# A change to a kernel

A Trainium2 kernel in Tile. Each change is traced through the code before it is run; then its result is given, and at the end why.

## The inputs

From the reference program:

~~~python
kernel_name = 'mk_prb_d1_jaxref_r8_2b400a'
_drawn_inputs = setup_inputs
def setup_inputs(seed: int=0):
    np.random.seed(seed)
    _w = jnp.asarray
    def _L0_attn_setup():
        import jax, jax.numpy as jnp
        import numpy as np
        B, S, D, H, F = (4, 1024, 128, 16, 64)
        DK = D // H
        EPS = 1e-06
        def _heads(x, W, b):
            y = jnp.einsum('bsd,de->bse', x, W) + b
            return y.reshape(x.shape[0], x.shape[1], H, DK).transpose(0, 2, 1, 3)
        key = jax.random.key(seed)
        ks = jax.random.split(key, 6)
        scale = 1.0 / np.sqrt(D)
        x = jax.random.normal(ks[0], (B, S, D), dtype=jnp.float32)
        Wq = jax.random.normal(ks[1], (D, D), dtype=jnp.float32) * scale
        Wk = jax.random.normal(ks[2], (D, D), dtype=jnp.float32) * scale
        Wv = jax.random.normal(ks[3], (D, D), dtype=jnp.float32) * scale
        Wo = jax.random.normal(ks[4], (D, D), dtype=jnp.float32) * scale
        rw = jax.random.normal(ks[5], (H, DK, F), dtype=jnp.float32) / np.sqrt(DK)
        zb = jnp.zeros((D,), dtype=jnp.float32)
        return {'x': x, 'Wq': Wq, 'bq': zb, 'Wk': Wk, 'bk': zb, 'Wv': Wv, 'bv': zb, 'Wo': Wo, 'bo': zb, 'rw': rw}
    _L0_attn_in = _L0_attn_setup()
    def _L0_ffn_setup():
        import jax, jax.numpy as jnp
        import numpy as np
        E, H, I = (8, 128, 512)
        B, S = (4, 256)
        key = jax.random.key(seed)
        k0, k1, k2, k3 = jax.random.split(key, 4)
        s = 0.02
        return {'hidden_states': jax.random.normal(k0, (B, S, H), dtype=jnp.float32), 'w1': jax.random.normal(k1, (E, H, I), dtype=jnp.float32) * s, 'b1': jnp.zeros((E, I), dtype=jnp.float32), 'w2': jax.random.normal(k2, (E, I, H), dtype=jnp.float32) * s, 'b2': jnp.zeros((E, H), dtype=jnp.float32), 'wr': jax.random.normal(k3, (H, E), dtype=jnp.float32) * s, 'br': jnp.zeros((E,), dtype=jnp.float32)}
    _L0_ffn_in = _L0_ffn_setup()
    _d = {'L0_attn_x': _L0_attn_in['x'], 'L0_attn_Wq': _L0_attn_in['Wq'], 'L0_attn_bq': _L0_attn_in['bq'], 'L0_attn_Wk': _L0_attn_in['Wk'], 'L0_attn_bk': _L0_attn_in['bk'], 'L0_attn_Wv': _L0_attn_in['Wv'], 'L0_attn_bv': _L0_attn_in['bv'], 'L0_attn_Wo': _L0_attn_in['Wo'], 'L0_attn_bo': _L0_attn_in['bo'], 'L0_attn_rw': _L0_attn_in['rw'], 'L0_ffn_w1': _L0_ffn_in['w1'], 'L0_ffn_b1': _L0_ffn_in['b1'], 'L0_ffn_w2': _L0_ffn_in['w2'], 'L0_ffn_b2': _L0_ffn_in['b2'], 'L0_ffn_wr': _L0_ffn_in['wr'], 'L0_ffn_br': _L0_ffn_in['br']}
    _x0 = _d['L0_attn_x']
    _d['L0_attn_x'] = jax.random.normal(jax.random.fold_in(jax.random.key(seed), 1), (16, 256, 128), dtype=_x0.dtype)
    del _x0
    return _d
def setup_inputs(seed=0):
    import zlib
    import numpy as np
    out = dict(_drawn_inputs(seed))
    spreads = {'L0_attn_bq': (0.0, 0.8),
     'L0_attn_bk': (0.0, 0.8),
     'L0_attn_bv': (0.0, 0.1),
     'L0_attn_bo': (0.0, 0.1),
     'L0_ffn_b1': (0.0, 0.636),
     'L0_ffn_b2': (0.0, 0.1),
     'L0_ffn_br': (0.0, 0.1)}
    factors = {}
    for name, (base, spread) in spreads.items():
        noise = np.random.default_rng([zlib.crc32(name.encode()), seed]).standard_normal(out[name].shape)
        drawn = base * np.exp(spread * noise) if base else spread * noise
        out[name] = jnp.asarray(drawn.astype(out[name].dtype))
    for name, factor in factors.items():
        out[name] = (out[name] * factor).astype(out[name].dtype)
    return out
~~~

## The kernel

This version passes the check below.

~~~python
from contextlib import ExitStack
import concourse.bass as bass
import concourse.tile as tile
from concourse import mybir
from concourse._compat import with_exitstack
from concourse.masks import make_identity, make_upper_triangular
F32 = mybir.dt.float32
I32 = mybir.dt.int32
AF = mybir.ActivationFunctionType
ALU = mybir.AluOpType
AX = mybir.AxisListType
PSUM = bass.MemoryType.PSUM
DRAM = bass.MemoryType.DRAM
P = 128
B, S, D = 16, 256, 128
NTOK = B * S
NT = NTOK // P
H, DK, F = 16, 8, 64
HF = H * F
NPAIR = H // 2
Q = 32
KW = P + 1
E, I = 8, 512
NC = I // P
NSLOT = NT + E - 1
W1O, W2O, B1O, B2O = 0, I, 2 * I, 2 * I + NC
WROW = B2O + D
EPS = 1e-6
LN_EPS = 1e-5
CHUNK_B = 4
NCHUNK = B // CHUNK_B
CT = 2 * CHUNK_B
XG = 3
FFN_FROM, FFN_TO = 7, 12
_COLS = {}
_n = 0
for _k, _w in [
    ("wv", D), ("wr", E), ("bv", D), ("br", E), ("bo", D),
    ("wq", D), ("wk", D), ("bq", 1), ("bk", 1), ("rwf", 2 * P), ("wo", D),
]:
    _COLS[_k] = (_n, _n + _w)
    _n += _w
CW = _n
CW0 = _COLS["bo"][1]
@with_exitstack
def attn_plus_top1_moe(ctx: ExitStack, tc: tile.TileContext, x, cpack, wpack, out):
    nc = tc.nc
    const = ctx.enter_context(tc.tile_pool(name="const", bufs=1))
    route = ctx.enter_context(tc.tile_pool(name="route", bufs=1))
    wpool = ctx.enter_context(tc.tile_pool(name="wpool", bufs=4))
    norm = ctx.enter_context(tc.tile_pool(name="norm", bufs=4))
    work = ctx.enter_context(tc.tile_pool(name="work", bufs=2))
    work3 = ctx.enter_context(tc.tile_pool(name="work3", bufs=3))
    dram = ctx.enter_context(tc.tile_pool(name="dram", bufs=1, space=DRAM))
    ps_f = ctx.enter_context(tc.tile_pool(name="ps_f", bufs=4, space=PSUM))
    ps_sm = ctx.enter_context(tc.tile_pool(name="ps_sm", bufs=3, space=PSUM))
    ps_h = ctx.enter_context(tc.tile_pool(name="ps_h", bufs=1, space=PSUM))
    x_v = x.rearrange("b (p j) d -> p b j d", j=2)
    out_v = out.rearrange("b (p j) d -> p b j d", j=2)
    xc = []
    for c in range(NCHUNK):
        t = const.tile([P, CHUNK_B, 2, D], F32, name=f"x_{c}")
        step = 2 if c == 0 else CHUNK_B
        for i in range(0, CHUNK_B, step):
            b0 = c * CHUNK_B + i
            nc.sync.dma_start(out=t[:, i : i + step], in_=x_v[:, b0 : b0 + step])
        xc.append(t)
    cw0 = const.tile([P, CW0], F32, name="cw0")
    nc.scalar.dma_start(out=cw0, in_=cpack[:, :CW0])
    cw1 = const.tile([P, CW - CW0], F32, name="cw1")
    nc.scalar.dma_start(out=cw1, in_=cpack[:, CW0:])
    def cst(k):
        a, z = _COLS[k]
        return cw0[:, a:z] if z <= CW0 else cw1[:, a - CW0 : z - CW0]
    wvr = cw0[:, : D + E]
    bv_bc, br_bc, bo_bc = cst("bv"), cst("br"), cst("bo")
    ident = const.tile([P, P], F32, name="ident")
    make_identity(nc, ident)
    tri = const.tile([P, P], F32, name="tri")
    make_upper_triangular(nc, tri, val=1.0, diag=True)
    ones = const.tile([P, P], F32, name="ones")
    nc.gpsimd.memset(ones, 1.0)
    zeros = const.tile([P, P], F32, name="zeros")
    nc.vector.memset(zeros, 0.0)
    iota_i = const.tile([P, NSLOT], I32, name="iota_i")
    nc.gpsimd.iota(iota_i, pattern=[[1, NSLOT]], base=0, channel_multiplier=0)
    iota_f = const.tile([P, NSLOT], F32, name="iota_f")
    nc.vector.tensor_copy(iota_f, iota_i)
    pid_i = const.tile([P, 1], I32, name="pid_i")
    nc.gpsimd.iota(pid_i, pattern=[[1, 1]], base=0, channel_multiplier=1)
    pid_f = const.tile([P, 1], F32, name="pid_f")
    nc.vector.tensor_copy(pid_f, pid_i)
    hid_i = const.tile([P, 1], I32, name="hid_i")
    nc.vector.tensor_scalar(hid_i, pid_i, 3, 1, ALU.logical_shift_right, ALU.bitwise_and)
    hid_f = const.tile([P, 1], F32, name="hid_f")
    nc.vector.tensor_copy(hid_f, hid_i)
    hmask = const.tile([P, P], F32, name="hmask")
    nc.vector.tensor_scalar(hmask[:, :F], hid_f.to_broadcast([P, F]), 0.0, None, ALU.is_equal)
    nc.vector.tensor_scalar(hmask[:, F:], hid_f.to_broadcast([P, F]), 1.0, None, ALU.is_equal)
    xs = dram.tile([NSLOT * P, D], F32, name="xs")
    ys = dram.tile([NSLOT * P, D], F32, name="ys")
    filled = nc.sync.dma_start(
        out=xs.rearrange("(p t) d -> p t d", p=P),
        in_=zeros.unsqueeze(1).to_broadcast([P, NSLOT, D]),
    )
    kps = []
    for i in range(2):
        t = const.tile([P, 2, NPAIR, KW], F32, name=f"kp_{i}")
        nc.gpsimd.memset(t[:, :, :, P:], EPS)
        kps.append(t)
    xn, xnT, vaug = [], [], []
    lg = route.tile([P, NT, E], F32, name="lg")
    for c in range(NCHUNK):
        xf = xc[c].rearrange("p b j d -> p (b j) d")
        st = norm.tile([P, CHUNK_B, 6], F32, name="st")
        for i in range(CHUNK_B):
            nc.vector.bn_stats(st[:, i, :], xc[c][:, i].rearrange("p j d -> p d j"))
        st3 = st.rearrange("p b (j s) -> p (b j) s", s=3)
        var = norm.tile([P, CT], F32, name="var")
        nc.vector.tensor_scalar(var, st3[:, :, 2], 1.0 / D, LN_EPS, ALU.mult, ALU.add)
        sd = norm.tile([P, CT], F32, name="sd")
        nc.scalar.activation(sd, var, AF.Sqrt)
        rs = norm.tile([P, CT], F32, name="rs")
        nc.vector.reciprocal(rs, sd)
        nc.vector.tensor_mul(rs, rs, var)
        nc.vector.tensor_add(sd, sd, rs)
        nc.vector.tensor_scalar_mul(sd, sd, 0.5)
        rstd = norm.tile([P, CT], F32, name="rstd")
        nc.vector.reciprocal(rstd, sd)
        nmr = norm.tile([P, CT], F32, name="nmr")
        nc.vector.scalar_tensor_tensor(nmr, st3[:, :, 1], -1.0, rstd, ALU.mult, ALU.mult)
        xn_c = const.tile([P, CT, D], F32, name=f"xn_{c}")
        xnT_c = const.tile([P, CT, P], F32, name=f"xnT_{c}")
        va_c = const.tile([P, CT, NPAIR, Q], F32, name=f"va_{c}")
        nc.gpsimd.memset(va_c[:, :, :, Q // 2 :], 1.0)
        for i in range(CT):
            nc.scalar.activation(
                xn_c[:, i, :], xf[:, i, :], AF.Identity, bias=nmr[:, i : i + 1], scale=rstd[:, i : i + 1]
            )
        for g in range(CT // 4):
            pt = ps_sm.tile([P, 4, P], F32, tag="sm", name="pt")
            for i in range(4):
                nc.tensor.transpose(pt[:, i, :], xn_c[:, 4 * g + i, :], ident)
            nc.scalar.copy(xnT_c[:, 4 * g : 4 * g + 4, :], pt)
        for g in range(CT // 2):
            pv = ps_f.tile([P, 2, D + E], F32, tag="f", name="pv")
            for i in range(2):
                nc.tensor.matmul(pv[:, i, :], xnT_c[:, 2 * g + i, :], wvr, start=True, stop=True)
            i0 = c * CT + 2 * g
            nc.vector.tensor_add(
                lg[:, i0 : i0 + 2, :], pv[:, :, D:], br_bc.unsqueeze(1).to_broadcast([P, 2, E])
            )
            nc.vector.tensor_add(
                va_c[:, 2 * g : 2 * g + 2, :, : Q // 2],
                pv[:, :, :D].rearrange("p t (h d) -> p t h d", d=Q // 2),
                bv_bc.rearrange("p (h d) -> p h d", d=Q // 2).unsqueeze(1).to_broadcast([P, 2, NPAIR, Q // 2]),
            )
        xn.append(xn_c)
        xnT.append(xnT_c)
        vaug.append(va_c)
    def bc_e(a):
        return a.unsqueeze(2).to_broadcast([P, NT, E])
    m1 = route.tile([P, NT], F32, name="m1")
    nc.vector.tensor_reduce(m1, lg, AX.X, ALU.max)
    oh = route.tile([P, NT, E], F32, name="oh")
    nc.vector.tensor_tensor(oh, lg, bc_e(m1), ALU.is_equal)
    rank = route.tile([P, E], F32, name="rank")
    nc.vector.tensor_scalar(rank, iota_f[:, :E], -1.0, float(E), ALU.mult, ALU.add)
    nc.vector.tensor_mul(oh, oh, rank.unsqueeze(1).to_broadcast([P, NT, E]))
    first = route.tile([P, NT], F32, name="first")
    nc.vector.tensor_reduce(first, oh, AX.X, ALU.max)
    nc.vector.tensor_tensor(oh, oh, bc_e(first), ALU.is_equal)
    ohf = oh.rearrange("p t e -> p (t e)")
    pref_ps = ps_sm.tile([P, NT, E], F32, tag="sm", name="pref_ps")
    nc.tensor.matmul(pref_ps.rearrange("p t e -> p (t e)"), tri, ohf, start=True, stop=True)
    tot_ps = ps_sm.tile([P, NT, E], F32, tag="sm", name="tot_ps")
    nc.tensor.matmul(tot_ps.rearrange("p t e -> p (t e)"), ones, ohf, start=True, stop=True)
    tot = route.tile([P, E, NT], F32, name="tot")
    nc.vector.tensor_copy(tot, tot_ps.rearrange("p t e -> p e t"))
    one_et = route.tile([P, E * NT], F32, name="one_et")
    nc.vector.memset(one_et, 1.0)
    run = route.tile([P, E, NT], F32, name="run")
    nc.vector.tensor_tensor_scan(
        run.rearrange("p e t -> p (e t)"), one_et, tot.rearrange("p e t -> p (e t)"), 0.0, ALU.mult, ALU.add
    )
    cnt = route.tile([P, E], F32, name="cnt")
    nc.vector.tensor_reduce(cnt, tot, AX.X, ALU.add)
    gt = route.tile([P, E, NT], F32, name="gt")
    edge = route.tile([P, NT], F32, name="edge")
    nc.vector.tensor_scalar_mul(edge, iota_f[:, :NT], float(P))
    nc.vector.tensor_tensor(
        gt,
        cnt.unsqueeze(2).to_broadcast([P, E, NT]),
        edge.unsqueeze(1).to_broadcast([P, E, NT]),
        ALU.is_gt,
    )
    ntile = route.tile([P, E], F32, name="ntile")
    nc.vector.tensor_reduce(ntile, gt, AX.X, ALU.add)
    cum = route.tile([P, E], F32, name="cum")
    nc.vector.tensor_tensor_scan(cum, one_et[:, :E], ntile, 0.0, ALU.mult, ALU.add)
    off = route.tile([P, E], F32, name="off")
    nc.vector.tensor_sub(off, cum, ntile)
    nc.vector.tensor_scalar(off, off, float(P), -1.0, ALU.mult, ALU.add)
    nc.vector.tensor_sub(off, off, run[:, :, NT - 1])
    nc.vector.tensor_add(off, off, cnt)
    nc.vector.tensor_sub(run, run, tot)
    nc.vector.tensor_add(run, run, off.unsqueeze(2).to_broadcast([P, E, NT]))
    slot = route.tile([P, NT, E], F32, name="slot")
    nc.vector.tensor_add(slot, pref_ps, run.rearrange("p e t -> p t e"))
    nc.vector.tensor_mul(slot, slot, oh)
    dest_f = route.tile([P, NT], F32, name="dest_f")
    nc.vector.tensor_reduce(dest_f, slot, AX.X, ALU.add)
    dest = route.tile([P, NT], I32, name="dest")
    routed = nc.vector.tensor_copy(dest, dest_f)
    le = route.tile([P, NSLOT, E], F32, name="le")
    nc.vector.tensor_tensor(
        le,
        cum.unsqueeze(1).to_broadcast([P, NSLOT, E]),
        iota_f.unsqueeze(2).to_broadcast([P, NSLOT, E]),
        ALU.is_le,
    )
    exp_f = route.tile([P, NSLOT], F32, name="exp_f")
    nc.vector.tensor_reduce(exp_f, le, AX.X, ALU.add)
    nc.vector.tensor_scalar(exp_f, exp_f, float(E - 1), float(P), ALU.min, ALU.mult)
    nc.vector.tensor_scalar(exp_f, exp_f, pid_f, None, ALU.add)
    wrow = route.tile([P, NSLOT], I32, name="wrow")
    nc.vector.tensor_copy(wrow, exp_f)
    def after(ins, earlier, why):
        tc.add_manual_dep(
            ins.ins,
            earlier.ins.name,
            mybir.DependencyInfo(mybir.DependencyClass.Sync, mybir.DependencyReason.DATA),
            reason=why,
        )
    scattered = []
    for i in range(NT):
        ins = nc.gpsimd.indirect_dma_start(
            out=xs[:, :],
            out_offset=bass.IndirectOffsetOnAxis(ap=dest[:, i : i + 1], axis=0),
            in_=xn[i // CT][:, i % CT, :],
            in_offset=None,
        )
        tc.declare_no_dep(ins.ins, group="slots", reason="the rows of one token each")
        tc.add_to_no_dep_group("slots", ins.ins)
        after(ins, filled, "zeros first")
        scattered.append(ins)
    lg2 = route.tile([P, NT, E], F32, name="lg2")
    nc.vector.scalar_tensor_tensor(lg2, oh, -3.0e38, lg, ALU.mult, ALU.add)
    gate = route.tile([P, NT], F32, name="gate")
    nc.vector.tensor_reduce(gate, lg2, AX.X, ALU.max)
    nc.vector.tensor_sub(gate, gate, m1)
    nc.scalar.activation(gate, gate, AF.Exp)
    nc.vector.tensor_scalar_add(gate, gate, 1.0)
    nc.vector.reciprocal(gate, gate)
    proj, feats = {}, {}
    def project(k):
        c, i0 = 4 * k // CT, 4 * k % CT
        rhs = xnT[c][:, i0 : i0 + 4, :].rearrange("p t k -> p (t k)")
        res = []
        for w, bias, name in (("wk", "bk", "kT"), ("wq", "bq", "qT")):
            pp = ps_sm.tile([P, 512], F32, tag="sm", name="pp")
            nc.tensor.matmul(pp, cst(w), rhs, start=True, stop=True)
            t = work.tile([P, 4, P], F32, name=name)
            nc.scalar.activation(t.rearrange("p t k -> p (t k)"), pp, AF.Identity, bias=cst(bias))
            res.append(t)
        proj[k] = res
    def key_features(b):
        kT = proj[b // 2][0]
        kp = kps[b % 2]
        pk = [ps_f.tile([P, 2, 2 * P], F32, tag="f", name="pk") for _ in range(4)]
        for t in range(2):
            for g in range(4):
                rows = slice(Q * g, Q * g + Q)
                nc.tensor.matmul(
                    pk[g][:, t, :], kT[rows, 2 * (b % 2) + t, :], cst("rwf")[rows], start=True, stop=True
                )
        for g in range(4):
            nc.scalar.activation(
                kp[:, :, 2 * g : 2 * g + 2, :P], pk[g].rearrange("p t (j f) -> p t j f", f=P), AF.Relu
            )
    def query_features(k, i):
        qT = proj[k][1].rearrange("p t k -> p (t k)")
        if i == 0:
            feats[k] = work.tile([P, NPAIR, 4 * P], F32, name="qpT")
        pq = [ps_f.tile([P, 512], F32, tag="f", name="pq") for _ in range(4)]
        for u in range(2):
            cols = slice(u * S, (u + 1) * S)
            for g in range(4):
                rows = slice(Q * g, Q * g + Q)
                nc.tensor.matmul(
                    pq[g][:, cols],
                    cst("rwf")[rows, i * P : (i + 1) * P],
                    qT[rows, cols],
                    start=True,
                    stop=True,
                )
        for g in range(4):
            nc.vector.tensor_scalar(feats[k][:, 2 * g + i, :], pq[g], 0.0, EPS, ALU.max, ALU.add)
    state = {}
    def keys_values(b):
        c, bl = b // CHUNK_B, b % CHUNK_B
        kp = kps[b % 2]
        pkv = ps_sm.tile([P, 2, KW], F32, tag="sm", name="pkv")
        for r in range(2):
            for t in range(2):
                for q in range(4):
                    j = 4 * r + q
                    nc.tensor.matmul(
                        pkv[Q * q : Q * q + Q, r, :],
                        vaug[c][:, 2 * bl + t, j, :],
                        kp[:, t, j, :],
                        start=(t == 0),
                        stop=(t == 1),
                    )
        kvm = work.tile([P, 2, P], F32, name="kvm")
        for r in range(2):
            nc.vector.scalar_tensor_tensor(
                kvm[:, r, :], pkv[:, r, :P], pkv[:, r, P:], hmask, ALU.add, ALU.mult
            )
        state[b] = kvm
    def transpose_kv(b):
        kvm = state[b]
        pt = ps_sm.tile([P, 2, P], F32, tag="sm", name="pt_kv")
        for r in range(2):
            nc.tensor.transpose(pt[:, r, :], kvm[:, r, :], ident)
        nd = work.tile([P, 2, 4, Q], F32, name="nd")
        nc.scalar.copy(nd.rearrange("p r q c -> p r (q c)"), pt)
        state[b] = nd
    def attend(b):
        nd = state[b]
        qpT = feats[b // 2]
        cols = slice((b % 2) * S, (b % 2 + 1) * S)
        pa = ps_sm.tile([P, 2, S], F32, tag="sm", name="pa")
        for r in range(2):
            for q in range(4):
                nc.tensor.matmul(
                    pa[Q * q : Q * q + Q, r, :], nd[:, r, q, :], qpT[:, 4 * r + q, cols], start=True, stop=True
                )
        at = work.tile([P, 2, S // Q, 2, 2, DK], F32, name="at")
        nc.vector.transpose(at.rearrange("p r b a h d -> p (r b a h d)"), pa.rearrange("p r s -> p (r s)"))
        den = work.tile([P, 2, S // Q, 2], F32, name="den")
        nc.vector.tensor_scalar_add(den, at[:, :, :, 1, :, 0], EPS)
        nc.vector.reciprocal(den, den)
        att = work.tile([P, S // Q, 2, 2, DK], F32, name="att")
        for r in range(2):
            nc.vector.tensor_mul(
                att[:, :, r], at[:, r, :, 0], den[:, r].unsqueeze(3).to_broadcast([P, S // Q, 2, DK])
            )
        attT = work.tile([P, 2, P], F32, name="attT")
        nc.vector.transpose(attT.rearrange("p t k -> p (t k)"), att.rearrange("p b r h d -> p (b r h d)"))
        state[b] = attT
    def output(b):
        c, bl = b // CHUNK_B, b % CHUNK_B
        attT = state.pop(b)
        pw = ps_sm.tile([P, 2, D], F32, tag="sm", name="pw")
        for t in range(2):
            nc.tensor.matmul(pw[:, t, :], attT[:, t, :], cst("wo"), start=True, stop=True)
        nc.vector.tensor_add(xc[c][:, bl], pw, xc[c][:, bl])
    def add_bias(c):
        xf = xc[c].rearrange("p b j d -> p (b j) d")
        ins = nc.vector.tensor_add(xf, xf, bo_bc.unsqueeze(1).to_broadcast([P, CT, D]))
        tc.add_manual_dep(
            ins.ins,
            routed.ins.name,
            mybir.DependencyInfo(mybir.DependencyClass.NoSync, mybir.DependencyReason.DATA),
            reason="behind the routing",
        )
    def combine(b):
        c, bl = b // CHUNK_B, b % CHUNK_B
        yg = work3.tile([P, 2, D], F32, name="yg")
        res = work3.tile([P, 2, D], F32, name="res")
        for t in range(2):
            i = 2 * b + t
            nc.gpsimd.indirect_dma_start(
                out=yg[:, t, :],
                out_offset=None,
                in_=ys[:, :],
                in_offset=bass.IndirectOffsetOnAxis(ap=dest[:, i : i + 1], axis=0),
            )
            nc.vector.scalar_tensor_tensor(
                res[:, t, :], yg[:, t, :], gate[:, i : i + 1], xc[c][:, bl, t, :], ALU.mult, ALU.add
            )
        nc.sync.dma_start(out=out_v[:, b], in_=res)
    fs = {}
    def ffn_in(s):
        if s % XG == 0:
            xg = work3.tile([P, XG, D], F32, name="xg")
            ins = nc.sync.dma_start(
                out=xg, in_=xs[s * P : (s + XG) * P, :].rearrange("(t p) d -> p t d", p=P)
            )
            for sc in scattered:
                after(ins, sc, "all tokens in their slots")
            fs["xg"] = xg
        w = wpool.tile([P, WROW], F32, name="w")
        nc.gpsimd.indirect_dma_start(
            out=w,
            out_offset=None,
            in_=wpack[:, :],
            in_offset=bass.IndirectOffsetOnAxis(ap=wrow[:, s : s + 1], axis=0),
        )
        pt = ps_sm.tile([P, P], F32, tag="sm", name="pt_x")
        nc.tensor.transpose(pt, fs["xg"][:, s % XG, :], ident)
        xT = work3.tile([P, P], F32, name="xT")
        nc.vector.tensor_copy(xT, pt)
        fs[s] = (w, xT)
    def ffn_up(s):
        w, xT = fs[s]
        ph = ps_h.tile([P, NC, P], F32, tag="h", name="ph")
        hT = work3.tile([P, NC, P], F32, name="hT")
        for i in range(NC):
            nc.tensor.matmul(ph[:, i, :], w[:, W1O + i * P : W1O + (i + 1) * P], xT, start=True, stop=True)
        for i in range(NC):
            nc.scalar.activation(hT[:, i, :], ph[:, i, :], AF.Gelu, bias=w[:, B1O + i : B1O + i + 1])
        fs[s] = (w, hT)
    def ffn_down(s):
        w, hT = fs.pop(s)
        py = ps_sm.tile([P, D], F32, tag="sm", name="py")
        for i in range(NC):
            nc.tensor.matmul(
                py, hT[:, i, :], w[:, W2O + i * P : W2O + (i + 1) * P], start=(i == 0), stop=(i == NC - 1)
            )
        y = work3.tile([P, D], F32, name="y")
        nc.vector.tensor_add(y, py, w[:, B2O:])
        nc.sync.dma_start(out=ys[s * P : (s + 1) * P, :], in_=y)
    def ffn_step(s):
        if s < NSLOT:
            yield lambda: ffn_in(s)
        if 0 <= s - 1 < NSLOT:
            yield lambda: ffn_up(s - 1)
        if 0 <= s - 2 < NSLOT:
            yield lambda: ffn_down(s - 2)
    def attn_step(b):
        k = b // 2
        if b < B:
            yield lambda: key_features(b)
        if 0 <= b - 1 < B:
            yield lambda: keys_values(b - 1)
        if b < B:
            yield lambda: query_features(k, b % 2)
        if 0 <= b - 2 < B:
            yield lambda: attend(b - 2)
        if 0 <= b - 1 < B:
            yield lambda: transpose_kv(b - 1)
        if b % 4 == 0 and b < B:
            yield lambda: add_bias(b // CHUNK_B)
        if b % 2 == 1 and k + 1 < B // 2:
            yield lambda: project(k + 1)
        if 0 <= b - 3 < B:
            yield lambda: output(b - 3)
    project(0)
    ffn_units = [u for s in range(NSLOT + 2) for u in ffn_step(s)]
    n_ffn = 0
    combined = 0
    for b in range(B + 3):
        units = list(attn_step(b))
        share = 0.0
        if b >= FFN_FROM:
            left = max(1, FFN_TO - b)
            share = (len(ffn_units) - n_ffn) / left / len(units)
        due = 0.0
        for u in units:
            u()
            due += share
            while due >= 1.0 and n_ffn < len(ffn_units):
                ffn_units[n_ffn]()
                n_ffn += 1
                due -= 1.0
        if b >= FFN_TO:
            while n_ffn < len(ffn_units):
                ffn_units[n_ffn]()
                n_ffn += 1
            while combined <= b - 4 and combined < 4 * (b - FFN_TO + 1):
                combine(combined)
                combined += 1
    while combined < B:
        combine(combined)
        combined += 1
def kernel(**inputs):
    import numpy as np
    import concourse.bacc as bacc
    from concourse.bass_utils import run_bass_kernel_spmd
    def a(n):
        return np.asarray(inputs[n])
    rw = a("L0_attn_rw")
    cpack = np.zeros((P, CW), dtype=np.float32)
    def put(k, v):
        cpack[:, _COLS[k][0] : _COLS[k][1]] = v
    for k, n in (("wv", "attn_Wv"), ("wq", "attn_Wq"), ("wk", "attn_Wk"), ("wr", "ffn_wr")):
        put(k, a(f"L0_{n}"))
    put("wo", a("L0_attn_Wo").reshape(2, 4, 2 * DK, D).transpose(1, 0, 2, 3).reshape(D, D))
    for k, n in (("bv", "attn_bv"), ("bo", "attn_bo"), ("br", "ffn_br")):
        put(k, a(f"L0_{n}")[None, :])
    for k, n in (("bq", "attn_bq"), ("bk", "attn_bk")):
        put(k, a(f"L0_{n}")[:, None])
    for h in range(H):
        rows = slice(h * DK, (h + 1) * DK)
        cf = _COLS["rwf"][0] + (h % 4) * F
        cpack[rows, cf : cf + F] = rw[h]
    arrays = {"x": np.ascontiguousarray(a("L0_attn_x")), "cpack": cpack}
    w1 = np.asarray(inputs["L0_ffn_w1"])
    w2 = np.asarray(inputs["L0_ffn_w2"]).reshape(E, NC, P, D).transpose(0, 2, 1, 3).reshape(E, P, NC * D)
    b1 = np.asarray(inputs["L0_ffn_b1"]).reshape(E, NC, P).transpose(0, 2, 1)
    b2 = np.broadcast_to(np.asarray(inputs["L0_ffn_b2"])[:, None, :], (E, P, D))
    arrays["wpack"] = np.ascontiguousarray(np.concatenate([w1, w2, b1, b2], axis=2).reshape(E * P, WROW))
    nc = bacc.Bacc("TRN2", target_bir_lowering=False, num_devices=1)
    fed, args = {}, []
    for n, v in arrays.items():
        fed[f"in_{n}_dram"] = v
        args.append(nc.dram_tensor(f"in_{n}_dram", v.shape, mybir.dt.from_np(v.dtype), kind="ExternalInput").ap())
    out = nc.dram_tensor("out_dram", (B, S, D), F32, kind="ExternalOutput").ap()
    with tile.TileContext(nc) as tc:
        attn_plus_top1_moe(tc, *args, out)
    r = run_bass_kernel_spmd(nc, [fed], core_ids=[0])
    return r.results[0]["out_dram"]
~~~

## The check

Each version is built for the chip and then run in the instruction-level simulator with its race detector on. The run must end, and the outputs must be finite and agree with the reference within bounds. A version can fail by a data race, a semaphore race, a deadlock, NaN or inf, wrong values, a read of memory that it has not written, or a refusal by the build. The simulator fills memory that was never written with NaN and refuses most reads of bytes that still belong to an earlier tile. Tile gives a tile its slot at its first write; tiles of one tag take their slots in the order in which the code first writes them, while other ready work may be reordered; a deadlock over slots is found when the kernel is built.

## Change 1, to the kernel above

~~~diff
--- before.py
+++ after.py
@@ -30,8 +30,9 @@
 CHUNK_B = 4
 NCHUNK = B // CHUNK_B
 CT = 2 * CHUNK_B
-XG = 3
-FFN_FROM, FFN_TO = 7, 12
+NONE = NTOK
+AHEAD = 3
+FFN_FROM, FFN_TO = 4, 15
 _COLS = {}
 _n = 0
 for _k, _w in [
@@ -47,8 +48,10 @@
     nc = tc.nc
     const = ctx.enter_context(tc.tile_pool(name="const", bufs=1))
     route = ctx.enter_context(tc.tile_pool(name="route", bufs=1))
-    wpool = ctx.enter_context(tc.tile_pool(name="wpool", bufs=4))
+    wpool = ctx.enter_context(tc.tile_pool(name="wpool", bufs=AHEAD + 2))
+    xpool = ctx.enter_context(tc.tile_pool(name="xpool", bufs=AHEAD + 2))
     norm = ctx.enter_context(tc.tile_pool(name="norm", bufs=4))
+    xnp = ctx.enter_context(tc.tile_pool(name="xnp", bufs=2))
     work = ctx.enter_context(tc.tile_pool(name="work", bufs=2))
     work3 = ctx.enter_context(tc.tile_pool(name="work3", bufs=3))
     dram = ctx.enter_context(tc.tile_pool(name="dram", bufs=1, space=DRAM))
@@ -80,16 +83,20 @@
     make_upper_triangular(nc, tri, val=1.0, diag=True)
     ones = const.tile([P, P], F32, name="ones")
     nc.gpsimd.memset(ones, 1.0)
-    zeros = const.tile([P, P], F32, name="zeros")
+    zeros = const.tile([1, P], F32, name="zeros")
     nc.vector.memset(zeros, 0.0)
-    iota_i = const.tile([P, NSLOT], I32, name="iota_i")
-    nc.gpsimd.iota(iota_i, pattern=[[1, NSLOT]], base=0, channel_multiplier=0)
-    iota_f = const.tile([P, NSLOT], F32, name="iota_f")
+    iota_i = const.tile([P, P], I32, name="iota_i")
+    nc.gpsimd.iota(iota_i, pattern=[[1, P]], base=0, channel_multiplier=0)
+    iota_f = const.tile([P, P], F32, name="iota_f")
     nc.vector.tensor_copy(iota_f, iota_i)
     pid_i = const.tile([P, 1], I32, name="pid_i")
     nc.gpsimd.iota(pid_i, pattern=[[1, 1]], base=0, channel_multiplier=1)
     pid_f = const.tile([P, 1], F32, name="pid_f")
     nc.vector.tensor_copy(pid_f, pid_i)
+    tok_i = const.tile([P, NT], I32, name="tok_i")
+    nc.gpsimd.iota(tok_i, pattern=[[S, B], [1, 2]], base=-NONE, channel_multiplier=2)
+    tok_f = const.tile([P, NT], F32, name="tok_f")
+    nc.vector.tensor_copy(tok_f, tok_i)
     hid_i = const.tile([P, 1], I32, name="hid_i")
     nc.vector.tensor_scalar(hid_i, pid_i, 3, 1, ALU.logical_shift_right, ALU.bitwise_and)
     hid_f = const.tile([P, 1], F32, name="hid_f")
@@ -97,20 +104,19 @@
     hmask = const.tile([P, P], F32, name="hmask")
     nc.vector.tensor_scalar(hmask[:, :F], hid_f.to_broadcast([P, F]), 0.0, None, ALU.is_equal)
     nc.vector.tensor_scalar(hmask[:, F:], hid_f.to_broadcast([P, F]), 1.0, None, ALU.is_equal)
-    xs = dram.tile([NSLOT * P, D], F32, name="xs")
-    ys = dram.tile([NSLOT * P, D], F32, name="ys")
-    filled = nc.sync.dma_start(
-        out=xs.rearrange("(p t) d -> p t d", p=P),
-        in_=zeros.unsqueeze(1).to_broadcast([P, NSLOT, D]),
-    )
+    xd = dram.tile([NTOK + 1, D], F32, name="xd")
+    yd = dram.tile([NTOK + 1, D], F32, name="yd")
+    xd_v = xd[:NTOK].rearrange("(b p j) d -> p b j d", p=P, j=2)
+    yd_v = yd[:NTOK].rearrange("(b p j) d -> p b j d", p=P, j=2)
     kps = []
     for i in range(2):
         t = const.tile([P, 2, NPAIR, KW], F32, name=f"kp_{i}")
         nc.gpsimd.memset(t[:, :, :, P:], EPS)
         kps.append(t)
-    xn, xnT, vaug = [], [], []
+    xnT, vaug = [], []
     lg = route.tile([P, NT, E], F32, name="lg")
-    for c in range(NCHUNK):
+    nc.sync.dma_start(out=xd[NTOK:], in_=zeros)
+    def layernorm(c):
         xf = xc[c].rearrange("p b j d -> p (b j) d")
         st = norm.tile([P, CHUNK_B, 6], F32, name="st")
         for i in range(CHUNK_B):
@@ -129,14 +135,17 @@
         nc.vector.reciprocal(rstd, sd)
         nmr = norm.tile([P, CT], F32, name="nmr")
         nc.vector.scalar_tensor_tensor(nmr, st3[:, :, 1], -1.0, rstd, ALU.mult, ALU.mult)
-        xn_c = const.tile([P, CT, D], F32, name=f"xn_{c}")
-        xnT_c = const.tile([P, CT, P], F32, name=f"xnT_{c}")
+        xn_c = xnp.tile([P, CT, D], F32, tag="xn", name="xn")
+        xnT_c = xnp.tile([P, CT, P], F32, tag="xnT", name="xnT", bufs=3)
         va_c = const.tile([P, CT, NPAIR, Q], F32, name=f"va_{c}")
         nc.gpsimd.memset(va_c[:, :, :, Q // 2 :], 1.0)
         for i in range(CT):
             nc.scalar.activation(
                 xn_c[:, i, :], xf[:, i, :], AF.Identity, bias=nmr[:, i : i + 1], scale=rstd[:, i : i + 1]
             )
+        nc.sync.dma_start(
+            out=xd_v[:, c * CHUNK_B : (c + 1) * CHUNK_B], in_=xn_c.rearrange("p (b j) d -> p b j d", j=2)
+        )
         for g in range(CT // 4):
             pt = ps_sm.tile([P, 4, P], F32, tag="sm", name="pt")
             for i in range(4):
@@ -155,103 +164,121 @@
                 pv[:, :, :D].rearrange("p t (h d) -> p t h d", d=Q // 2),
                 bv_bc.rearrange("p (h d) -> p h d", d=Q // 2).unsqueeze(1).to_broadcast([P, 2, NPAIR, Q // 2]),
             )
-        xn.append(xn_c)
         xnT.append(xnT_c)
         vaug.append(va_c)
-    def bc_e(a):
-        return a.unsqueeze(2).to_broadcast([P, NT, E])
-    m1 = route.tile([P, NT], F32, name="m1")
-    nc.vector.tensor_reduce(m1, lg, AX.X, ALU.max)
-    oh = route.tile([P, NT, E], F32, name="oh")
-    nc.vector.tensor_tensor(oh, lg, bc_e(m1), ALU.is_equal)
-    rank = route.tile([P, E], F32, name="rank")
-    nc.vector.tensor_scalar(rank, iota_f[:, :E], -1.0, float(E), ALU.mult, ALU.add)
-    nc.vector.tensor_mul(oh, oh, rank.unsqueeze(1).to_broadcast([P, NT, E]))
-    first = route.tile([P, NT], F32, name="first")
-    nc.vector.tensor_reduce(first, oh, AX.X, ALU.max)
-    nc.vector.tensor_tensor(oh, oh, bc_e(first), ALU.is_equal)
-    ohf = oh.rearrange("p t e -> p (t e)")
-    pref_ps = ps_sm.tile([P, NT, E], F32, tag="sm", name="pref_ps")
-    nc.tensor.matmul(pref_ps.rearrange("p t e -> p (t e)"), tri, ohf, start=True, stop=True)
-    tot_ps = ps_sm.tile([P, NT, E], F32, tag="sm", name="tot_ps")
-    nc.tensor.matmul(tot_ps.rearrange("p t e -> p (t e)"), ones, ohf, start=True, stop=True)
-    tot = route.tile([P, E, NT], F32, name="tot")
-    nc.vector.tensor_copy(tot, tot_ps.rearrange("p t e -> p e t"))
-    one_et = route.tile([P, E * NT], F32, name="one_et")
-    nc.vector.memset(one_et, 1.0)
-    run = route.tile([P, E, NT], F32, name="run")
-    nc.vector.tensor_tensor_scan(
-        run.rearrange("p e t -> p (e t)"), one_et, tot.rearrange("p e t -> p (e t)"), 0.0, ALU.mult, ALU.add
-    )
-    cnt = route.tile([P, E], F32, name="cnt")
-    nc.vector.tensor_reduce(cnt, tot, AX.X, ALU.add)
-    gt = route.tile([P, E, NT], F32, name="gt")
-    edge = route.tile([P, NT], F32, name="edge")
-    nc.vector.tensor_scalar_mul(edge, iota_f[:, :NT], float(P))
-    nc.vector.tensor_tensor(
-        gt,
-        cnt.unsqueeze(2).to_broadcast([P, E, NT]),
-        edge.unsqueeze(1).to_broadcast([P, E, NT]),
-        ALU.is_gt,
-    )
-    ntile = route.tile([P, E], F32, name="ntile")
-    nc.vector.tensor_reduce(ntile, gt, AX.X, ALU.add)
-    cum = route.tile([P, E], F32, name="cum")
-    nc.vector.tensor_tensor_scan(cum, one_et[:, :E], ntile, 0.0, ALU.mult, ALU.add)
-    off = route.tile([P, E], F32, name="off")
-    nc.vector.tensor_sub(off, cum, ntile)
-    nc.vector.tensor_scalar(off, off, float(P), -1.0, ALU.mult, ALU.add)
-    nc.vector.tensor_sub(off, off, run[:, :, NT - 1])
-    nc.vector.tensor_add(off, off, cnt)
-    nc.vector.tensor_sub(run, run, tot)
-    nc.vector.tensor_add(run, run, off.unsqueeze(2).to_broadcast([P, E, NT]))
-    slot = route.tile([P, NT, E], F32, name="slot")
-    nc.vector.tensor_add(slot, pref_ps, run.rearrange("p e t -> p t e"))
-    nc.vector.tensor_mul(slot, slot, oh)
-    dest_f = route.tile([P, NT], F32, name="dest_f")
-    nc.vector.tensor_reduce(dest_f, slot, AX.X, ALU.add)
-    dest = route.tile([P, NT], I32, name="dest")
-    routed = nc.vector.tensor_copy(dest, dest_f)
-    le = route.tile([P, NSLOT, E], F32, name="le")
-    nc.vector.tensor_tensor(
-        le,
-        cum.unsqueeze(1).to_broadcast([P, NSLOT, E]),
-        iota_f.unsqueeze(2).to_broadcast([P, NSLOT, E]),
-        ALU.is_le,
-    )
-    exp_f = route.tile([P, NSLOT], F32, name="exp_f")
-    nc.vector.tensor_reduce(exp_f, le, AX.X, ALU.add)
-    nc.vector.tensor_scalar(exp_f, exp_f, float(E - 1), float(P), ALU.min, ALU.mult)
-    nc.vector.tensor_scalar(exp_f, exp_f, pid_f, None, ALU.add)
-    wrow = route.tile([P, NSLOT], I32, name="wrow")
-    nc.vector.tensor_copy(wrow, exp_f)
-    def after(ins, earlier, why):
+    rt = {}
+    def routing():
+        def bc_e(a):
+            return a.unsqueeze(2).to_broadcast([P, NT, E])
+        m1 = route.tile([P, NT], F32, name="m1")
+        nc.vector.tensor_reduce(m1, lg, AX.X, ALU.max)
+        oh = route.tile([P, NT, E], F32, name="oh")
+        nc.vector.tensor_tensor(oh, lg, bc_e(m1), ALU.is_equal)
+        rank = route.tile([P, E], F32, name="rank")
+        nc.vector.tensor_scalar(rank, iota_f[:, :E], -1.0, float(E), ALU.mult, ALU.add)
+        nc.vector.tensor_mul(oh, oh, rank.unsqueeze(1).to_broadcast([P, NT, E]))
+        first = route.tile([P, NT], F32, name="first")
+        nc.vector.tensor_reduce(first, oh, AX.X, ALU.max)
+        nc.vector.tensor_tensor(oh, oh, bc_e(first), ALU.is_equal)
+        ohf = oh.rearrange("p t e -> p (t e)")
+        pref_ps = ps_sm.tile([P, NT, E], F32, tag="sm", name="pref_ps")
+        nc.tensor.matmul(pref_ps.rearrange("p t e -> p (t e)"), tri, ohf, start=True, stop=True)
+        tot_ps = ps_sm.tile([P, NT, E], F32, tag="sm", name="tot_ps")
+        nc.tensor.matmul(tot_ps.rearrange("p t e -> p (t e)"), ones, ohf, start=True, stop=True)
+        tot = route.tile([P, E, NT], F32, name="tot")
+        nc.vector.tensor_copy(tot, tot_ps.rearrange("p t e -> p e t"))
+        one_et = route.tile([P, E * NT], F32, name="one_et")
+        nc.vector.memset(one_et, 1.0)
+        run = route.tile([P, E, NT], F32, name="run")
+        nc.vector.tensor_tensor_scan(
+            run.rearrange("p e t -> p (e t)"), one_et, tot.rearrange("p e t -> p (e t)"), 0.0, ALU.mult, ALU.add
+        )
+        cnt = route.tile([P, E], F32, name="cnt")
+        nc.vector.tensor_reduce(cnt, tot, AX.X, ALU.add)
+        gt = route.tile([P, E, NT], F32, name="gt")
+        edge = route.tile([P, NT], F32, name="edge")
+        nc.vector.tensor_scalar_mul(edge, iota_f[:, :NT], float(P))
+        nc.vector.tensor_tensor(
+            gt,
+            cnt.unsqueeze(2).to_broadcast([P, E, NT]),
+            edge.unsqueeze(1).to_broadcast([P, E, NT]),
+            ALU.is_gt,
+        )
+        ntile = route.tile([P, E], F32, name="ntile")
+        nc.vector.tensor_reduce(ntile, gt, AX.X, ALU.add)
+        cum = route.tile([P, E], F32, name="cum")
+        nc.vector.tensor_tensor_scan(cum, one_et[:, :E], ntile, 0.0, ALU.mult, ALU.add)
+        off = route.tile([P, E], F32, name="off")
+        nc.vector.tensor_sub(off, cum, ntile)
+        nc.vector.tensor_scalar(off, off, float(P), -1.0, ALU.mult, ALU.add)
+        nc.vector.tensor_sub(off, off, run[:, :, NT - 1])
+        nc.vector.tensor_add(off, off, cnt)
+        nc.vector.tensor_sub(run, run, tot)
+        nc.vector.tensor_add(run, run, off.unsqueeze(2).to_broadcast([P, E, NT]))
+        slot = route.tile([P, NT, E], F32, name="slot")
+        nc.vector.tensor_add(slot, pref_ps, run.rearrange("p e t -> p t e"))
+        nc.vector.tensor_mul(slot, slot, oh)
+        dest_f = route.tile([P, NT], F32, name="dest_f")
+        nc.vector.tensor_reduce(dest_f, slot, AX.X, ALU.add)
+        dest = route.tile([P, NT], I32, name="dest")
+        nc.vector.tensor_copy(dest, dest_f)
+        lo_i = route.tile([P, NT], I32, name="lo_i")
+        nc.vector.tensor_scalar(lo_i, dest, P - 1, None, ALU.bitwise_and)
+        hi_i = route.tile([P, NT], I32, name="hi_i")
+        nc.vector.tensor_scalar(hi_i, dest, 7, None, ALU.logical_shift_right)
+        lo_f = route.tile([P, NT], F32, name="lo_f")
+        nc.vector.tensor_copy(lo_f, lo_i)
+        hi_f = route.tile([P, NT], F32, name="hi_f")
+        nc.vector.tensor_copy(hi_f, hi_i)
+        high = route.tile([P, NT, NSLOT], F32, name="high")
+        nc.vector.tensor_tensor(
+            high,
+            iota_f[:, :NSLOT].unsqueeze(1).to_broadcast([P, NT, NSLOT]),
+            hi_f.unsqueeze(2).to_broadcast([P, NT, NSLOT]),
+            ALU.is_equal,
+        )
+        nc.vector.tensor_mul(high, high, tok_f.unsqueeze(2).to_broadcast([P, NT, NSLOT]))
+        ps_tok = ps_sm.tile([P, NSLOT], F32, tag="sm", name="ps_tok")
+        for g in range(NT // CT):
+            tiles = slice(g * CT, (g + 1) * CT)
+            low = xnp.tile([P, CT, P], F32, tag="xn", name="low")
+            nc.vector.tensor_tensor(
+                low,
+                iota_f.unsqueeze(1).to_broadcast([P, CT, P]),
+                lo_f[:, tiles].unsqueeze(2).to_broadcast([P, CT, P]),
+                ALU.is_equal,
+            )
+            for i in range(g * CT, (g + 1) * CT):
+                nc.tensor.matmul(ps_tok, low[:, i % CT, :], high[:, i, :], start=(i == 0), stop=(i == NT - 1))
+        token = route.tile([P, NSLOT], I32, name="token")
+        routed = nc.vector.tensor_scalar_add(token, ps_tok, float(NONE))
+        le = route.tile([1, NSLOT, E], F32, name="le")
+        nc.vector.tensor_tensor(
+            le,
+            cum[:1].unsqueeze(1).to_broadcast([1, NSLOT, E]),
+            iota_f[:1, :NSLOT].unsqueeze(2).to_broadcast([1, NSLOT, E]),
+            ALU.is_le,
+        )
+        exp_f = route.tile([1, NSLOT], F32, name="exp_f")
+        nc.vector.tensor_reduce(exp_f, le, AX.X, ALU.add)
+        expert = route.tile([1, NSLOT], I32, name="expert")
+        nc.vector.tensor_scalar_min(expert, exp_f, float(E - 1))
+        lg2 = route.tile([P, NT, E], F32, name="lg2")
+        nc.vector.scalar_tensor_tensor(lg2, oh, -3.0e38, lg, ALU.mult, ALU.add)
+        gate = route.tile([P, NT], F32, name="gate")
+        nc.vector.tensor_reduce(gate, lg2, AX.X, ALU.max)
+        nc.vector.tensor_sub(gate, gate, m1)
+        nc.scalar.activation(gate, gate, AF.Exp)
+        nc.vector.tensor_scalar_add(gate, gate, 1.0)
+        nc.vector.reciprocal(gate, gate)
+        rt.update(token=token, expert=expert, gate=gate, routed=routed)
+    def after(ins, earlier, why, kind=mybir.DependencyClass.Sync):
         tc.add_manual_dep(
             ins.ins,
             earlier.ins.name,
-            mybir.DependencyInfo(mybir.DependencyClass.Sync, mybir.DependencyReason.DATA),
+            mybir.DependencyInfo(kind, mybir.DependencyReason.DATA),
             reason=why,
         )
-    scattered = []
-    for i in range(NT):
-        ins = nc.gpsimd.indirect_dma_start(
-            out=xs[:, :],
-            out_offset=bass.IndirectOffsetOnAxis(ap=dest[:, i : i + 1], axis=0),
-            in_=xn[i // CT][:, i % CT, :],
-            in_offset=None,
-        )
-        tc.declare_no_dep(ins.ins, group="slots", reason="the rows of one token each")
-        tc.add_to_no_dep_group("slots", ins.ins)
-        after(ins, filled, "zeros first")
-        scattered.append(ins)
-    lg2 = route.tile([P, NT, E], F32, name="lg2")
-    nc.vector.scalar_tensor_tensor(lg2, oh, -3.0e38, lg, ALU.mult, ALU.add)
-    gate = route.tile([P, NT], F32, name="gate")
-    nc.vector.tensor_reduce(gate, lg2, AX.X, ALU.max)
-    nc.vector.tensor_sub(gate, gate, m1)
-    nc.scalar.activation(gate, gate, AF.Exp)
-    nc.vector.tensor_scalar_add(gate, gate, 1.0)
-    nc.vector.reciprocal(gate, gate)
     proj, feats = {}, {}
     def project(k):
         c, i0 = 4 * k // CT, 4 * k % CT
@@ -359,47 +386,40 @@
     def add_bias(c):
         xf = xc[c].rearrange("p b j d -> p (b j) d")
         ins = nc.vector.tensor_add(xf, xf, bo_bc.unsqueeze(1).to_broadcast([P, CT, D]))
-        tc.add_manual_dep(
-            ins.ins,
-            routed.ins.name,
-            mybir.DependencyInfo(mybir.DependencyClass.NoSync, mybir.DependencyReason.DATA),
-            reason="behind the routing",
-        )
+        after(ins, rt["routed"], "behind the routing", mybir.DependencyClass.NoSync)
+    def fetch_y(b0, n):
+        yg = work3.tile([P, n, 2, D], F32, name="yg")
+        ins = nc.sync.dma_start(out=yg, in_=yd_v[:, b0 : b0 + n])
+        for sc in scattered:
+            after(ins, sc, "the rows of all tokens are in place")
+        for b in range(b0, b0 + n):
+            ygs[b] = yg[:, b - b0]
     def combine(b):
         c, bl = b // CHUNK_B, b % CHUNK_B
-        yg = work3.tile([P, 2, D], F32, name="yg")
         res = work3.tile([P, 2, D], F32, name="res")
         for t in range(2):
             i = 2 * b + t
-            nc.gpsimd.indirect_dma_start(
-                out=yg[:, t, :],
-                out_offset=None,
-                in_=ys[:, :],
-                in_offset=bass.IndirectOffsetOnAxis(ap=dest[:, i : i + 1], axis=0),
-            )
             nc.vector.scalar_tensor_tensor(
-                res[:, t, :], yg[:, t, :], gate[:, i : i + 1], xc[c][:, bl, t, :], ALU.mult, ALU.add
+                res[:, t, :], ygs[b][:, t, :], rt["gate"][:, i : i + 1], xc[c][:, bl, t, :], ALU.mult, ALU.add
             )
         nc.sync.dma_start(out=out_v[:, b], in_=res)
-    fs = {}
+    fs, ygs, scattered = {}, {}, []
+    def ffn_fetch(s):
+        xg = xpool.tile([P, D], F32, name="xg")
+        nc.gpsimd.indirect_dma_start(
+            out=xg,
+            out_offset=None,
+            in_=xd[:, :],
+            in_offset=bass.IndirectOffsetOnAxis(ap=rt["token"][:, s : s + 1], axis=0),
+        )
+        w = wpool.tile([P, WROW], F32, name="w")
+        e = nc.sync.value_load(rt["expert"][:1, s : s + 1], min_val=0, max_val=E - 1)
+        nc.sync.dma_start(out=w, in_=wpack[bass.ds(e, 1)].rearrange("e p w -> (e p) w"))
+        fs[s] = (w, xg)
     def ffn_in(s):
-        if s % XG == 0:
-            xg = work3.tile([P, XG, D], F32, name="xg")
-            ins = nc.sync.dma_start(
-                out=xg, in_=xs[s * P : (s + XG) * P, :].rearrange("(t p) d -> p t d", p=P)
-            )
-            for sc in scattered:
-                after(ins, sc, "all tokens in their slots")
-            fs["xg"] = xg
-        w = wpool.tile([P, WROW], F32, name="w")
-        nc.gpsimd.indirect_dma_start(
-            out=w,
-            out_offset=None,
-            in_=wpack[:, :],
-            in_offset=bass.IndirectOffsetOnAxis(ap=wrow[:, s : s + 1], axis=0),
-        )
+        w, xg = fs[s]
         pt = ps_sm.tile([P, P], F32, tag="sm", name="pt_x")
-        nc.tensor.transpose(pt, fs["xg"][:, s % XG, :], ident)
+        nc.tensor.transpose(pt, xg, ident)
         xT = work3.tile([P, P], F32, name="xT")
         nc.vector.tensor_copy(xT, pt)
         fs[s] = (w, xT)
@@ -421,8 +441,21 @@
             )
         y = work3.tile([P, D], F32, name="y")
         nc.vector.tensor_add(y, py, w[:, B2O:])
-        nc.sync.dma_start(out=ys[s * P : (s + 1) * P, :], in_=y)
+        ins = nc.gpsimd.indirect_dma_start(
+            out=yd[:, :],
+            out_offset=bass.IndirectOffsetOnAxis(ap=rt["token"][:, s : s + 1], axis=0),
+            in_=y,
+            in_offset=None,
+        )
+        tc.declare_no_dep(ins.ins, group="rows", reason="the rows of other tokens")
+        tc.add_to_no_dep_group("rows", ins.ins)
+        scattered.append(ins)
     def ffn_step(s):
+        if s == 0:
+            for i in range(AHEAD):
+                yield lambda i=i: ffn_fetch(i)
+        if s + AHEAD < NSLOT:
+            yield lambda: ffn_fetch(s + AHEAD)
         if s < NSLOT:
             yield lambda: ffn_in(s)
         if 0 <= s - 1 < NSLOT:
@@ -441,17 +474,24 @@
             yield lambda: attend(b - 2)
         if 0 <= b - 1 < B:
             yield lambda: transpose_kv(b - 1)
-        if b % 4 == 0 and b < B:
-            yield lambda: add_bias(b // CHUNK_B)
+        if b in (2, 3, 4, 5):
+            yield lambda: add_bias(b - 2)
         if b % 2 == 1 and k + 1 < B // 2:
             yield lambda: project(k + 1)
         if 0 <= b - 3 < B:
             yield lambda: output(b - 3)
+    layernorm(0)
+    layernorm(1)
     project(0)
     ffn_units = [u for s in range(NSLOT + 2) for u in ffn_step(s)]
     n_ffn = 0
     combined = 0
     for b in range(B + 3):
+        if b == 1:
+            layernorm(2)
+        if b == 2:
+            layernorm(3)
+            routing()
         units = list(attn_step(b))
         share = 0.0
         if b >= FFN_FROM:
@@ -469,10 +509,14 @@
             while n_ffn < len(ffn_units):
                 ffn_units[n_ffn]()
                 n_ffn += 1
-            while combined <= b - 4 and combined < 4 * (b - FFN_TO + 1):
+            while combined <= b - 4 and combined < 8 * (b - FFN_TO + 1):
+                if combined % 2 == 0:
+                    fetch_y(combined, 2)
                 combine(combined)
                 combined += 1
     while combined < B:
+        if combined % 2 == 0:
+            fetch_y(combined, 2)
         combine(combined)
         combined += 1
 def kernel(**inputs):
@@ -501,7 +545,7 @@
     w2 = np.asarray(inputs["L0_ffn_w2"]).reshape(E, NC, P, D).transpose(0, 2, 1, 3).reshape(E, P, NC * D)
     b1 = np.asarray(inputs["L0_ffn_b1"]).reshape(E, NC, P).transpose(0, 2, 1)
     b2 = np.broadcast_to(np.asarray(inputs["L0_ffn_b2"])[:, None, :], (E, P, D))
-    arrays["wpack"] = np.ascontiguousarray(np.concatenate([w1, w2, b1, b2], axis=2).reshape(E * P, WROW))
+    arrays["wpack"] = np.ascontiguousarray(np.concatenate([w1, w2, b1, b2], axis=2))
     nc = bacc.Bacc("TRN2", target_bir_lowering=False, num_devices=1)
     fed, args = {}, []
     for n, v in arrays.items():
~~~

### Trace

1. The hunks, in order.
- Constants: `NONE = 4096`, `AHEAD = 3`, FFN window 4 to 15; `XG` goes.
- Pools: `wpool` and new `xpool` get 5 bufs; new `xnp` has 2.
- Constant tiles: `zeros` becomes [1,128], `iota_*` [128,128], new `tok_i`, `tok_f`.
- DRAM: `xs`, `ys`, `filled` go; `xd`, `yd` [4097,128] come; `xd[NTOK:]` is zeroed.
- `layernorm(c)`: `xn_c` on tag `xn` (2 slots), `xnT_c` on tag `xnT` (3 slots); `xn_c` stored to `xd_v`.
- `routing()`: adds `lo`, `hi`, `high`, `low` (tag `xn`), `ps_tok` (tag `sm`), `token`, `expert`; the scatter into `xs` goes.
- `add_bias` uses `after`; new `fetch_y`; `combine` reads `ygs`.
- New `ffn_fetch`: gather `xg` from `xd`, `w` by register offset.
- `ffn_down` scatters `y` into `yd` by `token`, in no-dep group `rows`.
- Schedule: prefetch in `ffn_step`; `add_bias` at b = 2 to 5; layernorms and routing moved.
- Host: `wpack` stays [E,P,WROW].

2. Index arithmetic. `tok_i[p,(b,j)] = 256b + j + 2p - 4096`, and `xd_v` puts (b,p,j) at row 256b + 2p + j; both use tile index i = 2b + j as `lg` does. `ps_tok[m,s] = sum over p,i of low[p,i,m] * high[p,i,s]` yields tok - 4096 where a token has `dest = 128s + m`, and 0 where none has. Adding `float(NONE)` gives the token row or 4096. All values are integers of magnitude at most 4096 with one non-zero term per sum, so fp32 holds them. The group is `start=(i == 0)` to `stop=(i == NT - 1)` in its own tile. The indices agree with the layout.

3. Tag `xn`, 2 slots, written in order xn0, xn1, xn2, xn3, low0 to low3. Each xn is read by its own store and transposes only; each `low` by its 8 matmuls. Does holding `ps_tok` block tag `sm`? No other `sm` tile is written between its first matmul and `token`. No cycle forms.

4. Tag `xnT`, 3 slots. `project(k)` reads chunk k // 2. xnT0 is read by `project(0)` and by `project(1)` at b = 1. `layernorm(2)` at b = 1 takes the third slot. `layernorm(3)` at the start of b = 2 needs the slot of xnT0, whose last reader was emitted at b = 1. The three slots suffice.

5. `add_bias`. `rt["routed"]` exists at b = 2, since `routing()` runs before `units` are called. `output(0)` at b = 3 follows `add_bias(0)`; `add_bias(3)` at b = 5 follows `layernorm(3)`, which read `xc[3]` earlier in program order. Each chunk gets the bias once.

6. Tag `w`, 5 slots. `ffn_step(0)` yields fetch 0, 1, 2, then fetch 3, then `ffn_in(0)`. Step 1: fetch 4, in 1, up 0. Five `w` tiles are now live. Step 2: fetch 5, in 2, up 1, down 0. `w5` needs the slot of `w0`, whose last readers are in `ffn_down(0)`, written three units later. Does that close a cycle? `ffn_down(0)` needs `hT0`, `py` on `sm` and `y`. `ffn_in(2)` needs `xg2`, `ffn_up(1)` needs `w1`; both are already fetched. `w5` is first read in `ffn_up(5)`. The attention units in between use no sync-queue DMA before the FFN ends. Tile may place other ready work ahead, so `w5` waits for down(0) and nothing down(0) needs waits for `w5`. A middle step, s = 20: fetch 23 waits for down(18), the same pattern. The last fetch is 38 at s = 35. Tag `xg`: fetch 5 needs `xg0`, freed by `ffn_in(0)` earlier. The prefetch stalls but does not deadlock.

7. SBUF, bytes per partition. const: x 16384, cw0 2112, cw1 2568, ident, tri, ones, zeros, iota_i, iota_f, hmask 3584, tok 256, small tiles about 128, kp 2 x 8256 = 16512, va 32768: about 74.3 K. xnp: 8192 + 12288 = 20480. route: `high` 4992, `le` 1248, nine tiles of 1024 (lg, oh, tot, one_et, run, gt, slot, lg2 and margin) 9216, small about 2200: 17.7 K. wpool 5 x 4624 = 23120. xpool 2560. norm about 1.3 K. work x2: kT 2048, qT 2048, qpT 16384, kvm, nd 2048, at 2048, den 128, att, attT 2048: 53504. work3 x3: yg 2048, res 1024, xT 512, hT 2048, y 512: 18432. The total is about 211.4 K bytes against about 208 KiB = 212992 usable, by the Trainium skill, "SBUF — State Buffer". Exactly, route has eight 1024 tiles: 4992 + 1248 + 8192 + ten of 128 (m1, first, edge, dest_f, dest, lo_i, hi_i, lo_f, hi_f, gate: 1280) + token, exp_f, expert 480 + five of 32 (160) = 16352. Sum: 74320 + 20480 + 16352 + 23120 + 2560 + 1152 + 53504 + 18432 = 209920. That fits with about 3 KiB left.

8. Reads of DRAM. The gather names all of `xd[:, :]`: rows 0 to 4095 come from four stores, row 4096 from `zeros`, all emitted before fetch 0 at b = 4, and no no-dep declaration removes those edges. `fetch_y` reads `yd_v`, rows below 4096, each written once by a scatter. At b = 15 the remaining FFN units are flushed before the first `fetch_y`, so `scattered` holds all 39. Row 4096 of `yd` is never read. `yg` holds two batches and is consumed by the next two `combine` calls.

9. Writes to `yd`. There are 39 x 128 = 4992 slot rows for 4096 tokens, so 896 rows carry index 4096. With about 512 tokens per expert, each expert's last slot tile is partly empty, and trailing tiles are wholly empty. So several scatters write row 4096, each many times. The Trainium skill, "DMA: Bandwidth & Descriptors", says a repeated destination index in one scatter keeps one writer's data; in an unread row that leaves the outputs unharmed. Across scatters, is anything ordering them? `tc.declare_no_dep(ins.ins, group="rows", ...)` removes the write-after-write edge, and its reason, "the rows of other tokens", is false for row 4096. The same page says DMAs on one queue are not ordered in their writes, only by the completion semaphore. Indirect order: `y(s+3)` waits for scatter s through the 3 slots of `y`, so scatters three or more apart are ordered. Scatters one or two apart are not. At most 32 + 7 tiles are used and typically about 36; the tail slots 36, 37, 38 and the last partial tile all write row 4096 and lie adjacent. If all 39 were nearly needed, padding is still 896 rows, at most 127 per partial tile, so 8 experts hold at most 1016; adjacency then depends on counts, yet with random counts the padding of partial tiles averages 512, leaving about three empty tiles. The old scatter had unique `dest` rows, so its no-dep group was sound.

10. New operands. `token` and `expert` convert fp32 to int32 on VectorE, one PSUM input at most. `value_load` and `bass.ds` are not printed in their definitions; nothing is concluded from them.

11. Weighing. Space fits narrowly, slots do not cycle, indices agree. The first fault expected is the unordered pair of scatters onto `yd` row 4096, exposed by the no-dep group. The forecast is a data race in DRAM; outputs would otherwise be right.

Verdict before the run: it fails with a data race (chance of passing: 36 in 100).

### Result

The version failed with a data race.

~~~text
RaceCondition: Single-core race (core 0)
WRITE(yd_137) without proper synchronization with prior op WRITE(yd_137) that updates DMASW6_49 to 32, but this WRITE only waited on DMASW6_49 >= 16. Both are SDMA packets (numbered per (queue, engine) ring, over the whole run, in the order their producers registered them): prior is packets on SWDGE queue 0 (qPoolDynamic) engines 12,13,14,15 (#14 on engine 0); current is packets on SWDGE queue 0 (qPoolDynamic) engines 0,1,2,3,4,5,6,7,8,9,10,11,12,13,14,15 (#18 on engine 0): the two DMAs spray these bytes over their engines differently (or the simulator does not know which engine moves which by [cut]
Prior Instruction I-1188 :  PL DMACopy wait:S[DVE_49]>=201 out=[dt.float32@yd_137_set:[[128, 4097], [1, 128]]] in=[dt.float32@y_1184_set:[[128, 128], [1, 128]], dt.int32@token_598_set+3:[[39, 128], [1, 1]], R[Pool_last_index_1186]] queue=qPoolDynamic mode=Copy oob_is_err=True cce_op=AluOpType.bypass single_packet=False ant_dge_precooked=False  update:S[DMASW6_49]+=16
Current Instruction I-1314 :  PL DMACopy wait:S[DVE_49]>=208 out=[dt.float32@yd_137_set:[[128, 4097], [1, 128]]] in=[dt.float32@y_1310_set:[[128, 128], [1, 128]], dt.int32@token_598_set+5:[[39, 128], [1, 1]], R[Pool_last_index_1312]] queue=qPoolDynamic mode=Copy oob_is_err=True cce_op=AluOpType.bypass single_packet=False ant_dge_precooked=False  update:S[DMASW2_49]+=16
C
~~~

## Trying a fix

Step 9 found it: I-1188 and I-1314 scatter into `yd_137` by `token_598_set+3` and `+5`, two slots apart, and I-1314 waited only for DMASW6_49 >= 16, not 32. Removing the false "rows" declaration in `ffn_down` lets Tile wait for each earlier scatter's completion.

~~~diff
--- before.py
+++ after.py
@@ -448,6 +448,4 @@
             in_offset=None,
         )
-        tc.declare_no_dep(ins.ins, group="rows", reason="the rows of other tokens")
-        tc.add_to_no_dep_group("rows", ins.ins)
         scattered.append(ins)
     def ffn_step(s):
~~~

Without the declaration all 39 scatters overlap in `yd` for Tile, so each waits for the full count of the one before and row 4096 has one writing DMA at a time. A scatter waits only on earlier work, so no cycle is added, and no space changes. Repeats inside one scatter remain, in a row nobody reads. The main risk is a later fault, in `fetch_y` or the values, hidden until now. Chance of passing: 88 in 100.

The patched version passed the check.

The pass confirms that the unordered scatters were the fault, and the reads by `fetch_y` and the values behind them hold in the simulator; the version was not run on a chip. The patch cures the race for the check but adds more order than needed: scatters to different token rows now wait too. Distinct spare rows for the empty slots, with `xd` and `yd` enlarged and the added rows of `xd` zeroed, would make the declaration true (untested).

## Why change 1 failed

The deciding rule is from the Trainium skill, "DMA: Bandwidth & Descriptors": sharing a queue does not order the writes of two DMAs; a wait for the earlier one's completion semaphore does. Before the change, unique `dest` rows made the no-dep group sound. By the code, `fetch_y` reads only rows below `NTOK`, so whichever write wins row 4096, a chip's outputs would be unharmed (not run).

On a chip. Only the checker objects to this; by the code and the pages no harm to the result on a chip follows (not run).

The trace in hindsight. The forecast was right, and step 9 decided it. It pointed at the tail slots; the message shows the race met earlier, at slots 3 and 5, likely through the padding rows of partly filled tiles. Step 7 is false in three counts. "nine tiles of 1024" should be eight (`lg`, `oh`, `tot`, `one_et`, `run`, `gt`, `slot`, `lg2`), as the step itself corrected. `cw0` has `CW0` = 400 columns, so it takes 1600 bytes and not 2112. `norm` takes 4 x (96 + 5 x 32) = 1024 bytes, not 1.3 K or 1152. The sum is then about 209.3 K bytes, and the conclusion that it fits stands. The runs settle the open doubts: the build found space, found no slot cycle on `w`, and accepted `value_load` with `bass.ds`, which step 10 left unjudged. The patched version passed with the same tiles.

To carry over. When an indirect scatter is placed in a no-dep group, check whether any two of its DMAs can name the same destination row, for instance a dummy row for padding or empty entries, and count how far apart two DMAs must be before buffer reuse orders them.
